# A change to a kernel

A Trainium2 kernel in Tile for eight cores. Each change is traced through the code before it is run; then its result is given, and at the end why.

## The inputs

From the reference program:

~~~python
kernel_name = 'mk_xattn_ffn_d1_seqx_r4_7722c1'
~~~

The reference program's inputs, by name, type and shape, before any split over the cores:

~~~text
x: bfloat16 [32, 128, 256]
ctx_512: bfloat16 [32, 128, 128]
L0_xattn_Wq: bfloat16 [256, 256]
L0_xattn_bq: bfloat16 [256]
L0_xattn_Wk: bfloat16 [128, 256]
L0_xattn_bk: bfloat16 [256]
L0_xattn_Wv: bfloat16 [128, 256]
L0_xattn_bv: bfloat16 [256]
L0_xattn_Wo: bfloat16 [256, 256]
L0_xattn_bo: bfloat16 [256]
L0_ffn_router_w: bfloat16 [256, 8]
L0_ffn_router_b: bfloat16 [8]
L0_ffn_routed_w1: bfloat16 [8, 256, 128]
L0_ffn_routed_w3: bfloat16 [8, 256, 128]
L0_ffn_routed_w2: bfloat16 [8, 128, 256]
L0_ffn_shared_w1: bfloat16 [2, 256, 128]
L0_ffn_shared_w3: bfloat16 [2, 256, 128]
L0_ffn_shared_w2: bfloat16 [2, 128, 256]
~~~

## The kernel

This version passes the check below.

~~~python
import concourse.bass as bass
import concourse.tile as tile
from concourse import mybir
from concourse.libnrt import PhysicalAddress, get_dma_mask_from_physical, logical_to_physical_core_id
from concourse.masks import make_identity
NCORE = 8
F32 = mybir.dt.float32
BF = mybir.dt.bfloat16
FP = mybir.dt.float16
U32 = mybir.dt.uint32
I32 = mybir.dt.int32
ACT = mybir.ActivationFunctionType
ALU = mybir.AluOpType
ET = mybir.EngineType
NH = 16
DK = 16
EPS = 1e-5
def input_shard_spec():
    rows = (("core_a", "core_b", "hbm"), None, None)
    return {"x": rows, "ctx_512": rows}
def kernel(tc: tile.TileContext, ins: dict, outs: list) -> None:
    nc = tc.nc
    out = outs[0]
    x_d, ctx_d = ins["x"], ins["ctx_512"]
    V, S, G, T, SP = nc.vector, nc.scalar, nc.gpsimd, nc.tensor, nc.sync
    with (
        tc.sbuf_pool(name="const", bufs=1) as cp,
        tc.sbuf_pool(name="work", bufs=1) as wk,
        tc.sbuf_pool(name="ring", bufs=4) as rg,
        tc.tile_pool(name="ps_s", bufs=4, space=bass.MemoryType.PSUM) as ps_s,
        tc.tile_pool(name="ps_o", bufs=1, space=bass.MemoryType.PSUM) as ps_o,
        tc.tile_pool(name="ps_w", bufs=1, space=bass.MemoryType.PSUM) as ps_w,
        tc.tile_pool(name="ps_a", bufs=1, space=bass.MemoryType.PSUM) as ps_a,
    ):
        xs = cp.tile([128, 4, 256], BF, name="xs")
        cs = cp.tile([128, 4, 128], BF, name="cs")
        wq = cp.tile([128, 2, 256], BF, name="wq")
        wkk = cp.tile([128, 256], BF, name="wkk")
        wv = cp.tile([128, 256], BF, name="wv")
        wo = cp.tile([128, 2, 256], BF, name="wo")
        rw = cp.tile([128, 2, 8], BF, name="rw")
        w1 = cp.tile([128, 10, 2, 128], BF, name="w1")
        w3 = cp.tile([128, 10, 2, 128], BF, name="w3")
        w2 = cp.tile([128, 10, 256], BF, name="w2")
        bz = cp.tile([128, 1032], BF, name="bz")
        lands = [cp.tile([128, NCORE, n, 256], BF, name="land%d" % i) for i, n in enumerate((2, 1, 1))]
        res = cp.tile([128, 4, 256], BF, name="res")
        idb = cp.tile([128, 128], BF, name="idb")
        idf = cp.tile([128, 128], FP, name="idf")
        ones = cp.tile([128, 512], BF, name="ones")
        vaug = cp.tile([128, 4, NH, DK + 1], FP, name="vaug")
        mhalf = cp.tile([128, 4], F32, name="mhalf")
        iot = cp.tile([128, 8], U32, name="iot")
        par = cp.tile([128, 2], F32, name="par")
        sc1 = cp.tile([128, 2], F32, name="sc1")
        pi = cp.tile([128, 1], I32, name="pi")
        pj = cp.tile([128, 1], I32, name="pj")
        gpad = cp.tile([128, 4, 128], FP, name="gpad")
        sel = cp.tile([128, 2, 128], FP, name="sel")
        actd = cp.tile([128, 2], F32, name="actd")
        ctT = wk.tile([128, 4, 128], BF, name="ctT")
        ke = [wk.tile([128, 2, 512], FP, name="ke%d" % p) for p in range(2)]
        qT = wk.tile([128, 4, 2, 128], FP, name="qT")
        rza = wk.tile([128, 4, NH], F32, name="rza")
        xn2T = wk.tile([128, 2, 512], FP, name="xn2T")
        gb = wk.tile([128, 8, 512], FP, name="gb")
        acc = ps_a.tile([128, 4, 256], F32, name="acc")
        xr = x_d.rearrange("b p d -> p b d")
        def wview(n):
            return ins[n].rearrange("e (p k) h -> p e k h", k=2)
        with tc.manual_schedule(engines={ET.SP}):
            SP.dma_start(out=xs[:, 0:2, :], in_=xr[:, 0:2, :])
            S.dma_start(out=cs[:], in_=ctx_d.rearrange("b p d -> (b p) d").rearrange("(p j) d -> p j d", j=4))
            V.memset(ones[:], 1.0)
            make_identity(nc, idb[:])
            V.memset(bz[:].bitcast(F32), 0.0)
            SP.dma_start(out=xs[:, 2:4, :], in_=xr[:, 2:4, :])
            S.dma_start(out=wkk[:], in_=ins["L0_xattn_Wk"][:, :])
            def bias(eng, i, n, w=256):
                eng.dma_start(out=bz[0:1, i * 256:i * 256 + w], in_=ins[n][:].unsqueeze(0))
            SP.dma_start(out=wq[:], in_=ins["L0_xattn_Wq"].rearrange("(p k) n -> p k n", k=2))
            bias(S, 1, "L0_xattn_bk")
            bias(SP, 0, "L0_xattn_bq")
            SP.dma_start(out=wv[:], in_=ins["L0_xattn_Wv"][:, :])
            bias(SP, 2, "L0_xattn_bv")
            SP.dma_start(out=wo[:], in_=ins["L0_xattn_Wo"].rearrange("(p k) n -> p k n", k=2))
            bias(SP, 3, "L0_xattn_bo")
            bias(SP, 4, "L0_ffn_router_b", 8)
            SP.dma_start(out=rw[:], in_=ins["L0_ffn_router_w"].rearrange("(p k) e -> p k e", k=2))
            SP.dma_start(out=w1[:, 8:10], in_=wview("L0_ffn_shared_w1"))
            SP.dma_start(out=w3[:, 8:10], in_=wview("L0_ffn_shared_w3"))
            SP.dma_start(out=w2[:, 8:10], in_=ins["L0_ffn_shared_w2"].rearrange("e p d -> p e d"))
            SP.dma_start(out=w1[:, 0:8], in_=wview("L0_ffn_routed_w1"))
            SP.dma_start(out=w3[:, 0:8], in_=wview("L0_ffn_routed_w3"))
            SP.dma_start(out=w2[:, 0:8], in_=ins["L0_ffn_routed_w2"].rearrange("e p d -> p e d"))
            S.activation(actd[:], ones[:, 0:2], ACT.Exp, scale=0.0)
            wm = ps_w.tile([128, 512], F32, name="wm", tag="w")
            for _ in range(6):
                T.matmul(wm[:], lhsT=ones[:, 0:128], rhs=ones[:], start=True, stop=True)
            V.memset(mhalf[:], -0.5)
            V.memset(vaug[:, :, :, DK:DK + 1], 1.0)
            V.memset(gpad[:].bitcast(F32), 0.0)
            G.iota(pi[:], pattern=[[1, 1]], base=0, channel_multiplier=1)
            V.tensor_scalar(pj[:], pi[:], 4, 1, op0=ALU.logical_shift_right, op1=ALU.bitwise_and)
            G.iota(iot[:], pattern=[[1, 8]], base=0, channel_multiplier=0, allow_small_or_imprecise_dtypes=True)
            V.tensor_copy(idf[:], idb[:])
            V.tensor_copy(par[:, 1:2], pj[:])
            V.tensor_scalar(par[:, 0:1], par[:, 1:2], -1.0, 1.0, op0=ALU.mult, op1=ALU.add)
            def stats(srcs, tag, between={}):
                n = len(srcs)
                mv = wk.tile([128, n, 2], F32, name="mv" + tag)
                sts = []
                for i, src in enumerate(srcs):
                    st = rg.tile([128, 6], F32, name="st")
                    V.bn_stats(st[:], src)
                    sts.append(st)
                    if i in between:
                        between[i]()
                for i in range(n):
                    V.bn_aggr(mv[:, i, :], sts[i][:])
                rs = wk.tile([128, n], F32, name="rs" + tag)
                ve = wk.tile([128, n], F32, name="ve" + tag)
                V.tensor_scalar(ve[:], mv[:, :, 1], EPS, None, op0=ALU.add)
                G.tensor_tensor(rs[:], ve[:], mhalf[:, 0:n], op=ALU.pow)
                return mv, rs
            LN = {}
            XN = {}
            def ls(h, between={}):
                LN[h] = stats([xs[:, 2 * h + j, :] for j in range(2)], "a%d" % h, between)
                XN[h] = rg.tile([128, 2, 256], FP, name="xn")
            def ln(h, j, eng):
                mv, rs = LN[h]
                eng.tensor_scalar(XN[h][:, j, :], xs[:, 2 * h + j, :], mv[:, j, 0:1], rs[:, j:j + 1], op0=ALU.subtract, op1=ALU.mult)
            def lt(h):
                px = ps_w.tile([128, 2, 2, 128], FP, name="px", tag="w")
                for k in range(2):
                    for j in range(2):
                        T.transpose(px[:, k, j, :], XN[h][:, j, k::2], idf[:])
                xT = rg.tile([128, 2, 256], FP, name="xT")
                V.tensor_copy(xT[:], px[:].rearrange("p k j t -> p k (j t)"))
                LN[h] = xT
            def lq(h):
                for m in range(2):
                    pq = (ps_o if m == 0 else ps_w).tile([128, 2, 128], F32, name="pq", tag="ow"[m])
                    T.matmul(pq[:], lhsT=bz[:, m * 128:(m + 1) * 128], rhs=ones[:, 0:256], start=True, stop=False)
                    for k in range(2):
                        T.matmul(pq[:], lhsT=wq[:, k, m * 128:(m + 1) * 128], rhs=LN[h][:, k, :], start=False, stop=k == 1)
                    cpy(S if h == 0 else V, qT[:, 2 * h:2 * h + 2, m, :], pq[:])
            def ctxt():
                pt = ps_s.tile([128, 4, 128], BF, name="pt", tag="s")
                for j in range(4):
                    T.transpose(pt[:, j, :], cs[:, j, :], idb[:])
                V.tensor_copy(ctT[:].rearrange("d b (j q) -> d b j q", j=4), pt[:].rearrange("d j (b q) -> d b j q", b=4))
            def kproj(m):
                pk = ps_s.tile([128, 512], F32, name="pk", tag="s")
                T.matmul(pk[:], lhsT=wkk[:, m * 128:(m + 1) * 128], rhs=ctT[:].rearrange("p b t -> p (b t)"), start=True, stop=False)
                T.matmul(pk[:], lhsT=bz[:, 256 + m * 128:256 + (m + 1) * 128], rhs=ones[:], start=False, stop=True)
                PK[m] = pk
            PK = {}
            def kevac(m, c0, c1):
                for p in range(2):
                    if m == 0:
                        V.tensor_scalar(ke[p][:, m, c0:c1], PK[m][:, c0:c1], par[:, p:p + 1], None, op0=ALU.mult)
                    else:
                        S.mul(ke[p][:, m, c0:c1], PK[m][:, c0:c1], par[:, p:p + 1])
            def vproj(h, pool, tag, eng):
                pv = pool.tile([128, 2, 256], F32, name="pv", tag=tag)
                for j in range(2):
                    T.matmul(pv[:, j, :], lhsT=ctT[:, 2 * h + j, :], rhs=wv[:], start=True, stop=False)
                    T.matmul(pv[:, j, :], lhsT=ones[:, 0:128], rhs=bz[:, 512:768], start=False, stop=True)
                eng.tensor_copy(vaug[:, 2 * h:2 * h + 2, :, 0:DK], pv[:].rearrange("p b (h d) -> p b h d", d=DK))
            ETS = {}
            def sc(b, g0):
                pss = [ps_s.tile([128, 2, 2, 128], F32, name="psc", tag="s") for _ in range(2)]
                for m in range(2):
                    for p in range(2):
                        for i in range(2):
                            r = slice(32 * (g0 + i), 32 * (g0 + i) + 32)
                            T.matmul(pss[i][:, m, p, :], lhsT=ke[p][r, m, b * 128:(b + 1) * 128], rhs=qT[r, b, m, :], start=True, stop=True, skip_group_check=True)
                for i in range(2):
                    et = rg.tile([128, 2, 2, 128], BF, name="et", bufs=8)
                    S.activation(et[:], pss[i][:], ACT.Exp, scale=0.25)
                    ETS[b, g0 + i] = et
            PO = {}
            ON = {}
            def av(b, g0):
                if g0 == 0:
                    PO[b] = ps_o.tile([128, NH, DK + 1], F32, name="po", tag="o")
                for g in (g0, g0 + 1):
                    for m in range(2):
                        for p in range(2):
                            hd = m * 8 + 2 * g + p
                            T.matmul(PO[b][:, hd, :], lhsT=ETS[b, g][:, m, p, :], rhs=vaug[:, b, hd, :], start=True, stop=True, skip_group_check=True)
            def onorm(b):
                po = PO[b]
                V.reciprocal(rza[:, b, :], po[:, :, DK])
                on = rg.tile([128, NH, DK], FP, name="on")
                V.tensor_tensor(on[:], po[:, :, 0:DK], rza[:, b, :].unsqueeze(2).to_broadcast([128, NH, DK]), op=ALU.mult)
                ON[b] = on
            def cpy(eng, dst, src):
                if eng is S:
                    S.copy(dst, src)
                else:
                    eng.tensor_copy(dst, src)
            def ot(b, eng=V):
                onf = ON[b][:].rearrange("p h d -> p (h d)")
                pot = ps_w.tile([128, 2, 128], FP, name="pot", tag="w")
                for k in range(2):
                    T.transpose(pot[:, k, :], onf[:, k::2], idf[:])
                oT = rg.tile([128, 2, 128], FP, name="oT")
                cpy(eng, oT[:], pot[:])
                ON[b] = oT
            def resid(h):
                T.matmul(acc[:, 2 * h:2 * h + 2], lhsT=idb[:], rhs=xs[:, 2 * h:2 * h + 2, :], start=True, stop=False, skip_group_check=True)
                for j in range(2):
                    T.matmul(acc[:, 2 * h + j], lhsT=ones[:, 0:128], rhs=bz[:, 768:1024], start=False, stop=False, skip_group_check=True)
            def wout(b):
                for k in range(2):
                    T.matmul(acc[:, b, :], lhsT=ON[b][:, k, :], rhs=wo[:, k, :], start=False, stop=k == 1, skip_group_check=True)
                ON[b] = stats([acc[:, b, :]], "b%d" % b)
            def na(b):
                mv, rs = ON[b]
                xn2 = rg.tile([128, 256], FP, name="xn2")
                V.tensor_scalar(xn2[:], acc[:, b, :], mv[:, 0, 0:1], rs[:, 0:1], op0=ALU.subtract, op1=ALU.mult)
                ON[b] = xn2
            def nt(b, eng=V):
                px2 = ps_w.tile([128, 2, 128], FP, name="px2", tag="w")
                for k in range(2):
                    T.transpose(px2[:, k, :], ON[b][:, k::2], idf[:])
                cpy(eng, xn2T[:, :, b * 128:(b + 1) * 128], px2[:])
            def router(lo, n):
                pl = ps_w.tile([128, n, 8], F32, name="pl", tag="w")
                for j in range(n):
                    T.matmul(pl[:, j, :], lhsT=ones[:, 0:128], rhs=bz[:, 1024:1032], start=True, stop=False, skip_group_check=True)
                    for k in range(2):
                        T.matmul(pl[:, j, :], lhsT=xn2T[:, k, (lo + j) * 128:(lo + j + 1) * 128], rhs=rw[:, k, :], start=False, stop=k == 1, skip_group_check=True)
                lg = rg.tile([128, n, 8], F32, name="lg")
                V.tensor_copy(lg[:], pl[:])
                mx = rg.tile([128, n, 8], F32, name="mx")
                ix = rg.tile([128, n, 8], U32, name="ix")
                for j in range(n):
                    V.max(out=mx[:, j, :], in_=lg[:, j, :])
                for j in range(n):
                    V.max_index(ix[:, j, :], mx[:, j, :], lg[:, j, :])
                d = rg.tile([128, n, 1], F32, name="d")
                G.tensor_tensor(d[:], mx[:, :, 0:1], mx[:, :, 1:2], op=ALU.subtract)
                th = rg.tile([128, n, 1], F32, name="th")
                S.activation(th[:], d[:], ACT.Tanh, scale=0.5)
                oh = rg.tile([128, n, 2, 8], F32, name="oh")
                V.tensor_tensor(oh[:], iot[:].unsqueeze(1).unsqueeze(1).to_broadcast([128, n, 2, 8]), ix[:, :, 0:2].unsqueeze(3).to_broadcast([128, n, 2, 8]), op=ALU.is_equal)
                gt = rg.tile([128, n, 2], F32, name="gt")
                G.tensor_scalar(gt[:, :, 0:1], th[:], 0.5, 0.5, op0=ALU.mult, op1=ALU.add)
                G.tensor_scalar(gt[:, :, 1:2], th[:], -0.5, 0.5, op0=ALU.mult, op1=ALU.add)
                G.tensor_tensor(oh[:], oh[:], gt[:].unsqueeze(3).to_broadcast([128, n, 2, 8]), op=ALU.mult)
                gv = gpad[:, lo:lo + n, :].rearrange("p n (lo c) -> p n c lo", lo=4)[:, :, 0:2, :]
                G.tensor_tensor(gv, oh[:, :, 0, :].rearrange("p n (hi lo) -> p n hi lo", lo=4), oh[:, :, 1, :].rearrange("p n (hi lo) -> p n hi lo", lo=4), op=ALU.add)
            GT = {}
            def gtr(lo, n):
                pgt = ps_w.tile([128, n, 128], FP, name="pgt", tag="w")
                for j in range(n):
                    T.transpose(pgt[:, j, :], gpad[:, lo + j, :], idf[:])
                gT = rg.tile([128, n, 128], FP, name="gT")
                S.copy(gT[:], pgt[:])
                GT[lo] = gT
            def gbc(b0, n, l0):
                for i in range(2):
                    lo = l0 + i
                    r = slice(32 * lo, 32 * lo + 32)
                    pg = (ps_o, ps_w)[i].tile([128, 2, n * 128], F32, name="pg", tag="ow"[i])
                    for hi in range(2):
                        T.matmul(pg[:, hi, :], lhsT=sel[r, hi, :], rhs=GT[b0][r].rearrange("p n t -> p (n t)"), start=True, stop=True, skip_group_check=True)
                    S.copy(gb[:, lo::4, b0 * 128:(b0 + n) * 128], pg[:])
            def mksel():
                V.memset(sel[:].bitcast(F32), 0.0)
                idv = idf[:].rearrange("p (lo c) -> p lo c", lo=4)
                for hi in range(2):
                    V.tensor_reduce(sc1[:, hi:hi + 1], idv[:, :, hi], axis=mybir.AxisListType.X, op=ALU.add)
                for hi in range(2):
                    V.tensor_scalar(sel[:, hi, :], sel[:, hi, :], sc1[:, hi:hi + 1], None, op0=ALU.add)
            PP = {}
            def up(u):
                lo, n, es = u
                w = n * 128
                pp = ps_s.tile([128, 2, len(es), w], F32, name="pp", tag="s")
                for a, wt in ((0, w1), (1, w3)):
                    for i, e in enumerate(es):
                        for k in range(2):
                            T.matmul(pp[:, a, i, :], lhsT=wt[:, e, k, :], rhs=xn2T[:, k, lo * 128:lo * 128 + w], start=k == 0, stop=k == 1, skip_group_check=True)
                s = rg.tile([128, len(es), w], BF, name="s")
                S.activation(s[:], pp[:, 0], ACT.Silu)
                PP[u] = (pp, s)
            def mid(u):
                lo, n, es = u
                w = n * 128
                pp, s = PP[u]
                if es[0] < 8:
                    sg = rg.tile([128, len(es), w], BF, name="sg")
                    V.tensor_tensor(sg[:], s[:], gb[:, es[0]:es[-1] + 1:4, lo * 128:lo * 128 + w], op=ALU.mult)
                    s = sg
                m = rg.tile([128, len(es), w], BF, name="m")
                V.tensor_tensor(m[:], s[:], pp[:, 1], op=ALU.mult)
                PP[u] = m
            def down(u):
                lo, n, es = u
                for i, e in enumerate(es):
                    for j in range(n):
                        T.matmul(acc[:, lo + j, :], lhsT=PP[u][:, i, j * 128:(j + 1) * 128], rhs=w2[:, e, :], start=False, stop=e == 7, skip_group_check=True)
            ls(0)
            ls(1, {0: lambda: (ctxt(), ln(0, 0, V), ln(0, 1, V))})
            kproj(0)
            kproj(1)
            lt(0)
            ln(1, 0, G)
            kevac(0, 0, 128)
            kevac(1, 0, 128)
            lq(0)
            kevac(0, 128, 512)
            kevac(1, 128, 512)
            ln(1, 1, V)
            sc(0, 0)
            sc(0, 2)
            vproj(0, ps_o, "o", V)
            lt(1)
            lq(1)
            vproj(1, ps_w, "w", V)
            sc(1, 0)
            av(0, 0)
            sc(1, 2)
            av(0, 2)
            resid(0)
            resid(1)
            onorm(0)
            sc(2, 0)
            av(1, 0)
            ot(0)
            sc(2, 2)
            av(1, 2)
            wout(0)
            onorm(1)
            sc(3, 0)
            av(2, 0)
            ot(1)
            na(0)
            sc(3, 2)
            av(2, 2)
            wout(1)
            nt(0)
            onorm(2)
            av(3, 0)
            ot(2)
            na(1)
            av(3, 2)
            wout(2)
            nt(1)
            router(0, 2)
            onorm(3)
            UA = [(0, 2, (e,)) for e in (8, 9, 0, 4, 1, 5, 2, 6, 3, 7)]
            UB = [(2, 1, es) for es in ((8, 9), (0, 4), (1, 5), (2, 6), (3, 7))]
            UC = [(3, 1, es) for es in ((8, 9), (0, 4), (1, 5), (2, 6), (3, 7))]
            up(UA[0])
            na(2)
            ot(3, S)
            up(UA[1])
            mid(UA[0])
            nt(2)
            mksel()
            gtr(0, 2)
            wout(3)
            down(UA[0])
            gbc(0, 2, 0)
            up(UA[2])
            mid(UA[1])
            down(UA[1])
            up(UA[3])
            na(3)
            mid(UA[2])
            nt(3, S)
            up(UA[4])
            mid(UA[3])
            down(UA[2])
            gbc(0, 2, 2)
            router(2, 2)
            for i in range(5, 10):
                up(UA[i])
                mid(UA[i - 1])
                down(UA[i - 2])
            gtr(2, 1)
            gtr(3, 1)
            gbc(2, 1, 0)
            up(UB[0])
            mid(UA[9])
            down(UA[8])
            up(UB[1])
            mid(UB[0])
            down(UA[9])
            gbc(2, 1, 2)
            S.copy(res[:, 0, :], acc[:, 0, :])
            V.tensor_copy(res[:, 1, :], acc[:, 1, :])
        outr = out.rearrange("(r b) p d -> p b r d", b=4)
        def send(cc, i, lo, n):
            recv = cc.sems[i]
            for arm in tc.SwitchCoreId([ET.Pool, ET.SP], n=256):
                rank = arm.logical % NCORE
                root = arm.logical - rank
                me = arm.pa.phys
                if rank == 0:
                    total = 0
                    for r in range(1, NCORE):
                        src = logical_to_physical_core_id(root + r, arm.node_id_4, trn_type="TRN2")
                        total += bin(get_dma_mask_from_physical(src, me)).count("1")
                    if i == 0:
                        cc.wait_entry_barrier(synchronizes=[t[:] for t in lands])
                    SP.dma_start(outr[:, lo:lo + n, 0, :], res[:, lo:lo + n, :])
                    cc.wait_inc(recv, total, acquire=[lands[i][:]])
                    for j in range(lo, lo + n):
                        SP.dma_start(outr[:, j, 1:, :], lands[i][:, 1:, j - lo, :])
                else:
                    dst = logical_to_physical_core_id(root, arm.node_id_4, trn_type="TRN2")
                    pa = PhysicalAddress.from_phys(dst, node_id=arm.node_id_4)
                    cc.remote_dma(
                        lands[i][:, rank], res[:, lo:lo + n, :], remote_sem=recv,
                        pid=pa.pnc, routing_id=pa.rid, dma_engine_mask=get_dma_mask_from_physical(me, dst),
                    )
        with tc.collective(replica_groups=[list(range(NCORE))], shared_outs=[t[:] for t in lands], sems=3) as cc:
            send(cc, 0, 0, 2)
            with tc.manual_schedule(engines={ET.SP}):
                up(UB[2])
                mid(UB[1])
                down(UB[0])
                up(UB[3])
                mid(UB[2])
                down(UB[1])
                gbc(3, 1, 0)
                up(UB[4])
                mid(UB[3])
                down(UB[2])
                up(UC[0])
                mid(UB[4])
                down(UB[3])
                gbc(3, 1, 2)
                up(UC[1])
                mid(UC[0])
                down(UB[4])
                V.tensor_copy(res[:, 2, :], acc[:, 2, :])
            send(cc, 1, 2, 1)
            with tc.manual_schedule(engines={ET.SP}):
                for i in (2, 3, 4):
                    up(UC[i])
                    mid(UC[i - 1])
                    down(UC[i - 2])
                mid(UC[4])
                down(UC[3])
                down(UC[4])
                S.copy(res[:, 3, 0:128], acc[:, 3, 0:128])
                V.tensor_copy(res[:, 3, 128:256], acc[:, 3, 128:256])
            send(cc, 2, 3, 1)
~~~

## The check

Each version is built for the chip and then run in the instruction-level simulator with its race detector on. The run must end, and the outputs must be finite and agree with the reference within bounds. A version can fail by a data race, a semaphore race, a deadlock, NaN or inf, wrong values, a read of memory that it has not written, or a refusal by the build. The simulator fills memory that was never written with NaN and refuses most reads of bytes that still belong to an earlier tile. Tile gives a tile its slot at its first write; tiles of one tag take their slots in the order in which the code first writes them, while other ready work may be reordered; a deadlock over slots is found when the kernel is built.

## Change 1, to the kernel above

~~~diff
--- before.py
+++ after.py
@@ -64,11 +64,12 @@
         rza = wk.tile([128, 4, NH], F32, name="rza")
         xn2T = wk.tile([128, 2, 512], FP, name="xn2T")
         gb = wk.tile([128, 8, 512], FP, name="gb")
-        acc = ps_a.tile([128, 4, 256], F32, name="acc")
+        acc2 = [ps_a.tile([128, 2, 256], F32, name="acc%d" % i) for i in range(2)]
+        acc = [acc2[b % 2][:, b // 2, :] for b in range(4)]
         xr = x_d.rearrange("b p d -> p b d")
         def wview(n):
             return ins[n].rearrange("e (p k) h -> p e k h", k=2)
-        with tc.manual_schedule(engines={ET.SP}):
+        with tc.manual_schedule(engines={ET.PE, ET.Activation, ET.DVE, ET.Pool, ET.SP}):
             SP.dma_start(out=xs[:, 0:2, :], in_=xr[:, 0:2, :])
             S.dma_start(out=cs[:], in_=ctx_d.rearrange("b p d -> (b p) d").rearrange("(p j) d -> p j d", j=4))
             V.memset(ones[:], 1.0)
@@ -119,9 +120,7 @@
                 for i in range(n):
                     V.bn_aggr(mv[:, i, :], sts[i][:])
                 rs = wk.tile([128, n], F32, name="rs" + tag)
-                ve = wk.tile([128, n], F32, name="ve" + tag)
-                V.tensor_scalar(ve[:], mv[:, :, 1], EPS, None, op0=ALU.add)
-                G.tensor_tensor(rs[:], ve[:], mhalf[:, 0:n], op=ALU.pow)
+                G.scalar_tensor_tensor(rs[:], mv[:, :, 1], EPS, mhalf[:, 0:n], op0=ALU.add, op1=ALU.pow)
                 return mv, rs
             LN = {}
             XN = {}
@@ -211,17 +210,17 @@
                 cpy(eng, oT[:], pot[:])
                 ON[b] = oT
             def resid(h):
-                T.matmul(acc[:, 2 * h:2 * h + 2], lhsT=idb[:], rhs=xs[:, 2 * h:2 * h + 2, :], start=True, stop=False, skip_group_check=True)
+                T.matmul(acc2[h][:], lhsT=idb[:], rhs=xs[:, h::2, :], start=True, stop=False, skip_group_check=True)
                 for j in range(2):
-                    T.matmul(acc[:, 2 * h + j], lhsT=ones[:, 0:128], rhs=bz[:, 768:1024], start=False, stop=False, skip_group_check=True)
+                    T.matmul(acc2[h][:, j, :], lhsT=ones[:, 0:128], rhs=bz[:, 768:1024], start=False, stop=False, skip_group_check=True)
             def wout(b):
                 for k in range(2):
-                    T.matmul(acc[:, b, :], lhsT=ON[b][:, k, :], rhs=wo[:, k, :], start=False, stop=k == 1, skip_group_check=True)
-                ON[b] = stats([acc[:, b, :]], "b%d" % b)
+                    T.matmul(acc[b], lhsT=ON[b][:, k, :], rhs=wo[:, k, :], start=False, stop=k == 1, skip_group_check=True)
+                ON[b] = stats([acc[b]], "b%d" % b)
             def na(b):
                 mv, rs = ON[b]
                 xn2 = rg.tile([128, 256], FP, name="xn2")
-                V.tensor_scalar(xn2[:], acc[:, b, :], mv[:, 0, 0:1], rs[:, 0:1], op0=ALU.subtract, op1=ALU.mult)
+                V.tensor_scalar(xn2[:], acc[b], mv[:, 0, 0:1], rs[:, 0:1], op0=ALU.subtract, op1=ALU.mult)
                 ON[b] = xn2
             def nt(b, eng=V):
                 px2 = ps_w.tile([128, 2, 128], FP, name="px2", tag="w")
@@ -304,7 +303,7 @@
                 lo, n, es = u
                 for i, e in enumerate(es):
                     for j in range(n):
-                        T.matmul(acc[:, lo + j, :], lhsT=PP[u][:, i, j * 128:(j + 1) * 128], rhs=w2[:, e, :], start=False, stop=e == 7, skip_group_check=True)
+                        T.matmul(acc[lo + j], lhsT=PP[u][:, i, j * 128:(j + 1) * 128], rhs=w2[:, e, :], start=False, stop=e == 7, skip_group_check=True)
             ls(0)
             ls(1, {0: lambda: (ctxt(), ln(0, 0, V), ln(0, 1, V))})
             kproj(0)
@@ -317,85 +316,85 @@
             kevac(0, 128, 512)
             kevac(1, 128, 512)
             ln(1, 1, V)
-            sc(0, 0)
-            sc(0, 2)
-            vproj(0, ps_o, "o", V)
-            lt(1)
-            lq(1)
-            vproj(1, ps_w, "w", V)
-            sc(1, 0)
-            av(0, 0)
-            sc(1, 2)
-            av(0, 2)
-            resid(0)
-            resid(1)
-            onorm(0)
-            sc(2, 0)
-            av(1, 0)
-            ot(0)
-            sc(2, 2)
-            av(1, 2)
-            wout(0)
-            onorm(1)
-            sc(3, 0)
-            av(2, 0)
-            ot(1)
-            na(0)
-            sc(3, 2)
-            av(2, 2)
-            wout(1)
-            nt(0)
-            onorm(2)
-            av(3, 0)
-            ot(2)
-            na(1)
-            av(3, 2)
-            wout(2)
-            nt(1)
-            router(0, 2)
-            onorm(3)
-            UA = [(0, 2, (e,)) for e in (8, 9, 0, 4, 1, 5, 2, 6, 3, 7)]
-            UB = [(2, 1, es) for es in ((8, 9), (0, 4), (1, 5), (2, 6), (3, 7))]
-            UC = [(3, 1, es) for es in ((8, 9), (0, 4), (1, 5), (2, 6), (3, 7))]
-            up(UA[0])
-            na(2)
-            ot(3, S)
-            up(UA[1])
-            mid(UA[0])
-            nt(2)
-            mksel()
-            gtr(0, 2)
-            wout(3)
-            down(UA[0])
-            gbc(0, 2, 0)
-            up(UA[2])
-            mid(UA[1])
-            down(UA[1])
-            up(UA[3])
-            na(3)
-            mid(UA[2])
-            nt(3, S)
-            up(UA[4])
-            mid(UA[3])
-            down(UA[2])
-            gbc(0, 2, 2)
-            router(2, 2)
-            for i in range(5, 10):
-                up(UA[i])
-                mid(UA[i - 1])
-                down(UA[i - 2])
-            gtr(2, 1)
-            gtr(3, 1)
-            gbc(2, 1, 0)
-            up(UB[0])
-            mid(UA[9])
-            down(UA[8])
-            up(UB[1])
-            mid(UB[0])
-            down(UA[9])
-            gbc(2, 1, 2)
-            S.copy(res[:, 0, :], acc[:, 0, :])
-            V.tensor_copy(res[:, 1, :], acc[:, 1, :])
+        sc(0, 0)
+        sc(0, 2)
+        vproj(0, ps_o, "o", V)
+        lt(1)
+        lq(1)
+        vproj(1, ps_w, "w", V)
+        sc(1, 0)
+        av(0, 0)
+        sc(1, 2)
+        av(0, 2)
+        resid(0)
+        resid(1)
+        onorm(0)
+        sc(2, 0)
+        av(1, 0)
+        ot(0)
+        sc(2, 2)
+        av(1, 2)
+        wout(0)
+        onorm(1)
+        sc(3, 0)
+        av(2, 0)
+        ot(1)
+        na(0)
+        sc(3, 2)
+        av(2, 2)
+        wout(1)
+        nt(0)
+        onorm(2)
+        av(3, 0)
+        ot(2)
+        na(1)
+        av(3, 2)
+        wout(2)
+        nt(1)
+        router(0, 2)
+        onorm(3)
+        UA = [(0, 2, (e,)) for e in (8, 9, 0, 4, 1, 5, 2, 6, 3, 7)]
+        UB = [(2, 1, es) for es in ((8, 9), (0, 4), (1, 5), (2, 6), (3, 7))]
+        UC = [(3, 1, es) for es in ((8, 9), (0, 4), (1, 5), (2, 6), (3, 7))]
+        up(UA[0])
+        na(2)
+        ot(3, S)
+        up(UA[1])
+        mid(UA[0])
+        nt(2)
+        mksel()
+        gtr(0, 2)
+        wout(3)
+        down(UA[0])
+        gbc(0, 2, 0)
+        up(UA[2])
+        mid(UA[1])
+        down(UA[1])
+        up(UA[3])
+        na(3)
+        mid(UA[2])
+        nt(3, S)
+        up(UA[4])
+        mid(UA[3])
+        down(UA[2])
+        gbc(0, 2, 2)
+        router(2, 2)
+        for i in range(5, 10):
+            up(UA[i])
+            mid(UA[i - 1])
+            down(UA[i - 2])
+        gtr(2, 1)
+        gtr(3, 1)
+        gbc(2, 1, 0)
+        up(UB[0])
+        mid(UA[9])
+        down(UA[8])
+        up(UB[1])
+        mid(UB[0])
+        down(UA[9])
+        gbc(2, 1, 2)
+        S.copy(res[:, 0, :], acc[0])
+        V.tensor_copy(res[:, 1, :], acc[1])
         outr = out.rearrange("(r b) p d -> p b r d", b=4)
         def send(cc, i, lo, n):
             recv = cc.sems[i]
@@ -441,7 +440,7 @@
                 up(UC[1])
                 mid(UC[0])
                 down(UB[4])
-                V.tensor_copy(res[:, 2, :], acc[:, 2, :])
+                V.tensor_copy(res[:, 2, :], acc[2])
             send(cc, 1, 2, 1)
             with tc.manual_schedule(engines={ET.SP}):
                 for i in (2, 3, 4):
@@ -451,6 +450,6 @@
                 mid(UC[4])
                 down(UC[3])
                 down(UC[4])
-                S.copy(res[:, 3, 0:128], acc[:, 3, 0:128])
-                V.tensor_copy(res[:, 3, 128:256], acc[:, 3, 128:256])
+                S.copy(res[:, 3, 0:128], acc[3][:, 0:128])
+                V.tensor_copy(res[:, 3, 128:256], acc[3][:, 128:256])
             send(cc, 2, 3, 1)
~~~

### Trace

1. Hunks in diff order.
   - (a) `acc`, one PSUM tile [128,4,256] F32, becomes `acc2`, two tiles [128,2,256], plus a list `acc` of four views. The pool is `ps_a`, bufs=1.
   - (b) The first `manual_schedule` names PE, Activation, DVE, Pool and SP instead of SP alone.
   - (c) `stats` drops tile `ve` and its V add. One `G.scalar_tensor_tensor` does the add and the pow.
   - (d) `resid` writes `acc2[h]` from `xs[:, h::2, :]`.
   - (e) `wout`, `na` and `down` use `acc[b]`.
   - (f) Everything from `sc(0, 0)` to the `res` copies leaves the manual block by one indent.
   - (g) The later `res` copies read `acc[2]` and `acc[3]`.

2. PSUM space. Each `acc2` tile is 2*256*4 = 2048 bytes per partition, exactly one bank. `ps_s` tag "s" holds 4 banks, `ps_o` one, `ps_w` one, and `ps_a` now two tiles of one bank. The total is 8 of 8 banks; before it was 4+1+1+2, also 8.

3. Do the two tiles share one slot of a bufs=1 pool and block each other? They are named `acc0` and `acc1`. The unchanged lists `lands` ("land%d") and `ke` ("ke%d") sit in bufs=1 pools with all members live together, from the same comprehension form. Distinct names therefore give distinct slots.

4. Index map, all four: acc[0] = acc2[0][:,0], acc[1] = acc2[1][:,0], acc[2] = acc2[0][:,1], acc[3] = acc2[1][:,1]. `resid(0)` takes `xs[:, 0::2, :]`, batches 0 and 2, into acc2[0] slots 0 and 1. `resid(1)` takes `xs[:, 1::2, :]`, batches 1 and 3, into acc2[1]. Each batch's residual lands in the view that `wout(b)` and `down` address. The rhs is [128,2,256] and the output [128,2,256], 512 columns, one bank. The step of 2 lies on a free dimension, so partitions are untouched.

5. Accumulation flags. The Trainium skill's PSUM page says that a starting matmul clears the bits of its whole bank over the quadrants it writes. Does any start=True land on a bank that already holds a partial sum? The only one per accumulator bank is `T.matmul(acc2[h][:], ... start=True, stop=False`, which covers all 512 columns on 128 partitions. The bias, `wout` and `down` matmuls all carry start=False, so they add. Bias matmuls j=0 and 1 write `acc2[h][:, j, :]`, covering both halves. The starting matmul overlaps every later write to the bank, so the write-after-write dependency holds them behind it, even though the code is now freely scheduled.

6. Bank sharing between engines. Batch 0 now shares a bank with batch 2. While DVE runs `V.bn_stats` on acc[0] or `na(0)`, PE may want `wout(2)` or `down` in that bank. Both are views of one tile, and Tile serializes same-bank pairs of engines within a tensor. In `S.copy(res[:, 0, :], acc[0])` with `V.tensor_copy(res[:, 1, :], acc[1])`, the two engines now read different banks. At the end S reads `acc[3][:, 0:128]` while V reads `acc[3][:, 128:256]`: one bank of one tile, so serialized by the same tracking. No conflict is left unordered.

7. The fused pow. `G.scalar_tensor_tensor(rs[:], mv[:, :, 1], EPS, mhalf[:, 0:n], op0=ALU.add, op1=ALU.pow)` computes (var + EPS) ** -0.5, the old result. Shapes: n=2 in `ls`, n=1 in `wout`; `mv[:, :, 1]` is [128,n], `mhalf[:, 0:n]` is [128,n] and `rs` is [128,n]. All are SBUF F32, so the rule that GpSimd cannot touch PSUM is kept. `mv` is filled by `V.bn_aggr` and `mhalf` by `V.memset(mhalf[:], -0.5)` before; Tile emits the DVE-to-Pool waits. The operators already ran on this engine: `ALU.pow` in the old `G.tensor_tensor`, and a two-op form with `op1=ALU.add` in `G.tensor_scalar`. Whether this instruction form is accepted on Pool, the Trainium skill does not say. The printed lines show no conflicting operand.

8. Fixed order in the prologue. With every engine listed, could a program-order instruction wait for something later on its own queue? Slot walk:
   - Tag "w": `wm` (6 matmuls), then `px` in `lt(0)`, freed by `V.tensor_copy(xT[:], ...)`, then `pq` m=1, freed by `cpy(S, ...)`.
   - Tag "o": `pq` m=0 only.
   - Tag "s": `pt`, `pk` 0 and `pk` 1, three of four slots.
   - Ring: 4 `st`, 2 `xn` and 1 `xT` against bufs=4.

   Every slot reuse waits on an instruction written earlier, so there is no cycle.

9. Data order in the prologue. On DVE: `bn_stats` twice, `bn_aggr` twice, then in `ls(1)` one `bn_stats`, followed by `ctxt`'s copy and `ln(0, 0, V)`, `ln(0, 1, V)`. Those need `rs` "a0", which Pool computes from already issued aggregates. Pool then runs the "a1" pow before `ln(1, 0, G)`. PE transposes `cs` using `idb`, made earlier. `lt(0)` follows `ln(0, ...)`. `kevac` reads `par`, written before. Producers precede consumers everywhere.

10. The dedented body. The functions and the dicts `PK`, `ETS`, `PO`, `ON`, `GT` and `PP` stay in the kernel's scope, and the order of calls is unchanged. On engines other than SP this part was already left to the scheduler, so the freedom is not new. SP has no compute there; its next commands come in `send`. Tiles "et" (bufs=8) and "s" (4) are first written in the same code order.
    - `sc(0, 0)` needs two "s" slots: one free and `pt`'s.
    - `sc(0, 2)` waits for `kevac` to release the two `pk` slots; those instructions precede it.
    - `vproj(0, ps_o, "o", V)` follows `pq`, released by `cpy`.
    - A middle place: `av(1, 0)` rewrites "o" after `onorm(0)` has read `po`.
    - The last: `gbc(2, 1, 2)` follows the copies of `gbc(2, 1, 0)`.

11. Tail. `V.tensor_copy(res[:, 2, :], acc[2])` follows `down(UB[4])`, and the acc[3] copies follow `down(UC[4])`; both are reads after writes on tracked views. `UC` matmuls into acc2[1] slot 1 leave acc[1] alone, already copied. `send` and its three semaphores are unchanged.

12. Weighing. No fault was found. The riskiest new accesses are the Pool `scalar_tensor_tensor`, whose acceptance the printed lines only make plausible, and the new bank pairing, closed by the starting matmul covering the full bank in `T.matmul(acc2[h][:], ...)`. The forecast is that the version passes, with a build refusal as the main remaining risk.

Verdict before the run: it passes the check (chance of passing: 84 in 100).

### Result

The version was refused by the build.

~~~text
ValueError: I-204: Engine Pool is invalid for TensorScalarPtr instruction. Must be DVE. A scalar_tensor_tensor runs only on the Vector engine (DVE), and the compiler refuses the program. Use nc.vector.scalar_tensor_tensor
~~~

## Trying a fix

The build refuses a `scalar_tensor_tensor` placed on Pool: the message calls it `TensorScalarPtr` and allows it on DVE only. The single such line is `G.scalar_tensor_tensor(rs[:], mv[:, :, 1], EPS, mhalf[:, 0:n], op0=ALU.add, op1=ALU.pow)`, which change 1 put into `stats`, where a V add into `ve` and a G `pow` had stood. The first call, `ls(0)`, already emits it, and every later `stats` call would repeat it. The repair has to form (var + EPS) ** -0.5 with instructions that their engine accepts. Moving the fused form to V is what the message proposes, but `pow` appears only on G here. A G `tensor_scalar` add into `rs`, then the former G `tensor_tensor` with `pow` in place, keeps `ve` and the V add out. No other printed line has the slip.

~~~diff
--- before.py
+++ after.py
@@ -121,5 +121,6 @@
                     V.bn_aggr(mv[:, i, :], sts[i][:])
                 rs = wk.tile([128, n], F32, name="rs" + tag)
-                G.scalar_tensor_tensor(rs[:], mv[:, :, 1], EPS, mhalf[:, 0:n], op0=ALU.add, op1=ALU.pow)
+                G.tensor_scalar(rs[:], mv[:, :, 1], EPS, None, op0=ALU.add)
+                G.tensor_tensor(rs[:], rs[:], mhalf[:, 0:n], op=ALU.pow)
                 return mv, rs
             LN = {}
~~~

Both forms have run on Pool in this kernel, `tensor_scalar` in `router` and `pow` through `tensor_tensor`; the in-place output is like that of `oh`. Tile orders the second instruction behind the first on `rs`, and no tile is added, so PSUM stays at 8 banks. The single-operator form on Pool is a small risk. The larger one is a fault hidden behind the refusal, in the fixed prologue or in the paired accumulator banks; the walk through both showed none. Chance of passing: 86 in 100.

The patched version passed the check.

The run confirms that the refusal is gone and that the rest of the change builds and passes; it was not run on a chip. The patch cures the fault for the check by replacing the refused form. It gives up only the fusion into one instruction: Pool now issues two, while `ve` and the Vector add stay out. The add with a single operator is accepted on Pool. No other place needs mending.

## Why change 1 failed

The build's message states the rule that decides: a fused scalar-tensor-tensor is for the Vector engine alone. Shapes, dtypes and memories of the operands do not enter into it. Before the change, the add was a `tensor_scalar` on Vector and the power a plain `tensor_tensor` on Pool, each a form that its engine accepts.

On a chip. The build refuses this version, so no program exists and nothing reaches a chip.

The trace in hindsight. Step 7 went wrong. It supported the new instruction with "The operators already ran on this engine", taking `ALU.pow` in a `G.tensor_tensor` and two operators in a `G.tensor_scalar` as signs that the fused form would be accepted on `G`. Operators do not carry that permission from one form to another. The step did leave acceptance open, and step 12 named a build refusal as the main remaining risk, yet the forecast was a pass at 84 in 100.

The printed code gave a hint, not proof: the starting kernel kept a separate `ve` tile and a Vector add before the Pool power, and nowhere used `scalar_tensor_tensor` on `G`. The Trainium skill's VectorE page names `scalar_tensor_tensor` among the Vector instructions.

Steps 2 and 5, on the bank count and on the starting matmul that covers its whole bank, hold, and the patched version passed with both parts in place.

To carry over. When a change fuses two instructions into one new form on GpSimd, check that this form exists on that engine; the same operators running there in other forms do not show it, and a `scalar_tensor_tensor` is accepted only on the Vector engine.
